# A change to a kernel

A Trainium2 kernel in Tile. Each change is traced through the code before it is run; then its result is given, and at the end why.

## The inputs

From the reference program:

~~~python
kernel_name = 'mk_gnn_preln_d1_gnn_r16_14283c'
_drawn_inputs = setup_inputs
def setup_inputs(seed: int=0):
    np.random.seed(seed)
    _w = jnp.asarray
    def _rec_inputs():
        import jax
        import jax.numpy as jnp
        _gk = jax.random.key(seed)
        x = -0.000202 + 1 * jax.random.normal(jax.random.fold_in(_gk, 1), (6250, 128), jnp.float32)
        src = jax.random.randint(jax.random.fold_in(_gk, 2), (200000,), 0, 6250, jnp.int32)
        dst = jnp.minimum((6250 * jax.random.uniform(jax.random.fold_in(_gk, 3), (200000,)) ** 2.0).astype(jnp.int32), 99999)
        _o = jnp.argsort(dst, stable=True)
        src = src[_o]
        dst = dst[_o]
        return (x, src, dst)
    x, src, dst = _rec_inputs()
    def _L0_gnn_setup():
        import jax, jax.numpy as jnp
        import numpy as np
        N = 3125
        E = 50000
        DIN = 128
        H = 256
        DOUT = 128
        NEG_SLOPE = 0.01
        def _lin(key, din, dout):
            return jax.random.normal(key, (din, dout), jnp.float32) * (1.0 / np.sqrt(din))
        def _sage_conv(x, src, dst, Wl, bl, Wr):
            agg = jax.ops.segment_max(x[src], dst, num_segments=x.shape[0])
            agg = jnp.where(jnp.isfinite(agg), agg, 0.0)
            return agg @ Wl + bl + x @ Wr
        key = jax.random.key(seed)
        ks = jax.random.split(key, 10)
        return {'x': jax.random.normal(ks[0], (N, DIN), jnp.float32), 'edge_index': jax.random.randint(ks[1], (2, E), 0, N, dtype=jnp.int64), 'Wl1': _lin(ks[2], DIN, H), 'bl1': jnp.zeros((H,), jnp.float32), 'Wr1': _lin(ks[3], DIN, H), 'Wl2': _lin(ks[4], H, H), 'bl2': jnp.zeros((H,), jnp.float32), 'Wr2': _lin(ks[5], H, H), 'Wl3': _lin(ks[6], H, DOUT), 'bl3': jnp.zeros((DOUT,), jnp.float32), 'Wr3': _lin(ks[7], H, DOUT)}
    _L0_gnn_all = _L0_gnn_setup()
    _L0_gnn_in = {k: v for k, v in _L0_gnn_all.items() if k in ('Wl1', 'bl1', 'Wr1', 'Wl2', 'bl2', 'Wr2', 'Wl3', 'bl3', 'Wr3')}
    del _L0_gnn_all
    return {'x': x, 'src': src, 'dst': dst, 'L0_gnn_Wl1': _L0_gnn_in['Wl1'], 'L0_gnn_bl1': _L0_gnn_in['bl1'], 'L0_gnn_Wr1': _L0_gnn_in['Wr1'], 'L0_gnn_Wl2': _L0_gnn_in['Wl2'], 'L0_gnn_bl2': _L0_gnn_in['bl2'], 'L0_gnn_Wr2': _L0_gnn_in['Wr2'], 'L0_gnn_Wl3': _L0_gnn_in['Wl3'], 'L0_gnn_bl3': _L0_gnn_in['bl3'], 'L0_gnn_Wr3': _L0_gnn_in['Wr3']}
def setup_inputs(seed=0):
    import zlib
    import numpy as np
    out = dict(_drawn_inputs(seed))
    spreads = {'L0_gnn_bl1': (0.0, 0.27), 'L0_gnn_bl2': (0.0, 0.1), 'L0_gnn_bl3': (0.0, 0.285)}
    factors = {}
    for name, (base, spread) in spreads.items():
        noise = np.random.default_rng([zlib.crc32(name.encode()), seed]).standard_normal(out[name].shape)
        drawn = base * np.exp(spread * noise) if base else spread * noise
        out[name] = jnp.asarray(drawn.astype(out[name].dtype))
    for name, factor in factors.items():
        out[name] = (out[name] * factor).astype(out[name].dtype)
    return out
~~~

## The kernel

This version passes the check below. Parts that the changes do not touch are left out, as marked.

~~~python
import itertools
from contextlib import ExitStack
import concourse.bass as bass
import concourse.tile as tile
from concourse import mybir
from concourse._compat import with_exitstack
from concourse.masks import make_identity
F32 = mybir.dt.float32
F32R = mybir.dt.float32r
BF16 = mybir.dt.bfloat16
I32 = mybir.dt.int32
I16 = mybir.dt.int16
# ... lines 13 to 22 left out
CUT = 64
# ... lines 24 to 33 left out
NEAR, FIRST, MID, HI = 20, 30, 18, 11
# ... lines 35 to 39 left out
HOT, HOTS, MORE = 1024, 6, 1
# ... lines 41 to 43 left out
def kernel_body(ctx: ExitStack, tc: tile.TileContext, x, src, dst,
# ... lines 45 to 55 left out
    REST = E - FULL * T
# ... lines 57 to 62 left out
    WIDE = list(range(VT, HI))
    NARROW = list(range(FIRST, NT)) + list(range(MID, FIRST)) + list(range(HI, MID))
    NW, NN = len(WIDE), len(NARROW)
    BOTH = NEAR + FIRST - MID
    GROUPS = (
# ... lines 68 to 73 left out
    PLANES = [units + (EXTRA if k == 1 else []) for k, units in enumerate(GROUPS)]
    LISTS = ([("n", i) for i in range(NEAR)],) + GROUPS[1:]
# ... lines 76 to 78 left out
    TILES = [[tile_of(u) for u in units] for units in LISTS]
    NL = len(LISTS)
    assert all(len(CAPS[k]) == len(LISTS[k]) and CAPS[k][0] < DEEP[k] for k in range(NL))
# ... lines 82 to 87 left out
    ring = main.enter_context(tc.tile_pool(name="ring", bufs=1))
    fields = ExitStack()
    edge = fields.enter_context(tc.tile_pool(name="edge", bufs=1, side="right"))
    tables = [dram.tile([NT * P + 1, f], F32, name=f"table{i}") for i, f in enumerate(widths)]
# ... lines 92 to 94 left out
    pairs = [None] + [
        [dram.tile([P, 2, 2, f], F32, name=f"pair{i}_{g}") for g in range(NG)]
        for i, f in enumerate(widths) if i
    ]
    across = [None] + [dram.tile([NT, P, f], F32, name=f"across{i}") for i, f in enumerate(widths) if i]
    best = {
        (f, k): dram.tile([len(LISTS[k]) * P + 2, f], F32, name=f"best{f}_{k}")
        for f in (D, H) for k in range(NL)
# ... lines 103 to 105 left out
    ODD = [sum(w == "w" for w, _ in units) for units in PLANES]
    IW = [(len(units) + ODD[k]) * P for k, units in enumerate(PLANES)]
    idx = [dram.tile([NG, IW[k]], U8, name=f"idx{k}") for k in range(len(GROUPS))]
    DW = [2 * len(units) * P for units in PLANES]
    FW = [DW[k] // (2 if k else 1) for k in range(len(GROUPS))]
    OW = [n * P for n in ODD]
    far = [dram.tile([P, NG, FW[k]], U8, name=f"far{k}") for k in range(len(GROUPS))]
    picks = [dram.tile([len(LISTS[k]) * P, DEEP[k]], I16, name=f"picks{k}") for k in range(NL)]
# ... lines 114 to 168 left out
    before = const.tile([P, P], F32, name="before")
    nc.vector.tensor_scalar(before, iota_f, part_f, None, op0=OP.is_gt)
# ... lines 171 to 307 left out
    def row(u):
        w, i = u
        if w == "n":
            n = WINDOW[i >= NEAR]
            o, at = rows_n[:, i, :n], at_i[:, NARROW[i] : NARROW[i] + 1]
        elif i < NW:
            o, at = rows_w[:, i, :], at_i[:, WIDE[i] : WIDE[i] + 1]
        else:
            o, at = rows_w[:, i, :CUT], pos_i[:, i - NW : i - NW + 1]
        nc.gpsimd.indirect_dma_start(
            out=o, out_offset=None, in_=singly, in_offset=bass.IndirectOffsetOnAxis(ap=at, axis=0)
# ... lines 319 to 343 left out
    jobs = []
    for n in range(len(BLOCKS) + 2):
        for s, back in ((0, 0), (1, 1), (2, 1), (3, 2)):
            if 0 <= n - back < len(BLOCKS):
                jobs.append((stages[s], BLOCKS[n - back]))
    for stage, b in jobs[:4]:
        stage(b)
    rest = jobs[4:]
    for i in range(NEAR):
        window(ORDER[i])
        while rest and len(jobs) - 4 - len(rest) <= i * (len(jobs) - 4) / 17:
            stage, b = rest.pop(0)
# ... lines 356 to 365 left out
    ell = [keep.tile([P, len(LISTS[k]), DEEP[k]], I16, name=f"ell{k}") for k in range(NL)]
    end_i = [keep.tile([P, len(LISTS[k])], I32, name=f"end_i{k}") for k in range(NL)]
    picked = [edge.tile([P, len(LISTS[k]), DEEP[k]], I16, name=f"picked{k}") for k in range(NL)]
    to_i = [edge.tile([P, len(LISTS[k])], I32, name=f"to_i{k}") for k in range(NL)]
    left_n = [edge.tile([P, len(LISTS[k])], F32, name=f"left_n{k}") for k in range(NL)]
    down = [const.tile([P, DEEP[k] + 1], F32, name=f"down{k}") for k in range(NL)]
    lim = [const.tile([P, DEEP[k]], F32, name=f"lim{k}") for k in range(NL)]
    def list_consts():
        for k in range(NL):
            m = DEEP[k]
            nc.vector.tensor_scalar(down[k], iota_f[:, : m + 1], -1.0, float(m), op0=OP.mult, op1=OP.add)
            most = [P * sum(c >= v for c in CAPS[k]) for v in range(m, 0, -1)]
# ... lines 378 to 396 left out
    def repeated(seen, b, J):
# ... lines 398 to 400 left out
        while d < J:
# ... lines 402 to 413 left out
    def flag_rows(us, S):
        n, W = len(us), width_of(us)
        r = rows_of(us)
        wide = us[0][0] == "w"
        J = CUT if wide else CB
        b = S(3, I32, n, J)
        if wide:
# ... lines 421 to 437 left out
        if wide and us[0][1] >= NW:
# ... lines 439 to 443 left out
            x = rows_of([("x", i - NW) for _, i in us])
# ... lines 445 to 454 left out
    def pick_rows(k, i0, us, S):
        n, W, most = len(us), width_of(us), DEEP[k]
        m = min(most, NARROWLY[k]) if us[0][0] == "n" else most
        whole = S(0, F32, n, W)
        nc.vector.tensor_copy(whole, rows_of(us)[:, :, :W])
        top = S(2, F32, n, m)
        for i in range(n):
            for o in range(0, m, 8):
                nc.vector.max(out=top[:, i, o : o + 8], in_=whole[:, i, :])
                if o + 8 < m:
                    nc.vector.match_replace(
                        out=whole[:, i, :], in_to_replace=top[:, i, o : o + 8], in_values=whole[:, i, :], imm_value=0.0
                    )
        nc.vector.tensor_scalar(picked[k][:, i0 : i0 + n, :m], top, -float(LEAF), 0.0, op0=OP.add, op1=OP.max)
        there = S(0, F32, n, m)
        nc.vector.tensor_scalar(there, top, float(LEAF), None, op0=OP.is_ge)
# ... lines 471 to 477 left out
    def rank_rows(k, S, pool):
        n, V = len(LISTS[k]), DEEP[k] + 1
# ... lines 480 to 497 left out
        at = pool.tile([P, len(LISTS[0])], F32, tag="rank_f", name="rank_f")
        nc.vector.reduce_sum(at[:, :n], run.rearrange("p v n -> p n v"), axis=AX.X)
        at_r = pool.tile([P, len(LISTS[0])], I32, tag="rank_i", name="rank_i")
        nc.vector.tensor_scalar(at_r[:, :n], at[:, :n], -1.0, None, op0=OP.add)
        lo = pool.tile([P, len(LISTS[0])], I32, tag="rank_lo", name="rank_lo")
# ... lines 503 to 505 left out
        has = pool.tile([P, len(LISTS[0])], F32, tag="rank_h", name="rank_h")
        nc.vector.tensor_scalar(has[:, :n], left_n[k], 0.0, None, op0=OP.is_gt)
        nc.vector.scalar_tensor_tensor(at[:, :n], to_i[k], -float(n * P), has[:, :n], op0=OP.add, op1=OP.mult)
        i = 0
        while i < n:
            w, j = LISTS[k][i]
            us = [(w, j)]
            while i + len(us) < n and LISTS[k][i + len(us)] == (w, j + len(us)) and not (w == "w" and j + len(us) == NW):
                us.append((w, j + len(us)))
            if not (w == "w" and j >= NW):
                nc.vector.tensor_scalar(has[:, : len(us)], count_of(us), 0.0, None, op0=OP.is_le)
                nc.vector.tensor_add(at[:, i : i + len(us)], at[:, i : i + len(us)], has[:, : len(us)])
            i += len(us)
        nc.vector.tensor_scalar(end_i[k], at[:, :n], float(n * P), None, op0=OP.add)
        nc.vector.tensor_tensor(sums[:, 0, : V - 1], p[:, 1, : V - 1], lim[k], op=OP.is_gt)
        nc.vector.reduce_sum(over[:, k : k + 1], sums[:, 0, : V - 1], axis=AX.X)
    sent = {k: [] for k in range(NL)}
    gap_t = const.tile([P, 1], F32, name="gap_t")
    def send_row(k, i):
        nc.gpsimd.memset(gap_t, 0.0)
        s = nc.gpsimd.indirect_dma_start(
            out=picks[k], out_offset=bass.IndirectOffsetOnAxis(ap=to_i[k][:, i : i + 1], axis=0),
            in_=picked[k][:, i, :], in_offset=None,
        )
        for j in sent[k]:
            tc.declare_no_dep(s.ins, j.ins, reason="rows are disjoint")
        sent[k].append(s)
    def load_ell(k):
        n = len(LISTS[k])
        nc.sync.dma_start(ell[k], picks[k].rearrange("(p q) m -> p q m", q=n))
    last_i = keep.tile([P, VT], I32, name="last_i")
    mask_v = keep.tile([P, NV * P], BF16, name="mask_v")
    def virtual():
# ... lines 539 to 548 left out
        nc.tensor.matmul(v_p, before, nrow, start=True, stop=False)
# ... lines 550 to 576 left out
        for c in range(VT):
# ... lines 578 to 581 left out
            sels.append(sel)
# ... lines 583 to 616 left out
    def window_check():
        for i, (c0, c1, n) in enumerate(
# ... lines 619 to 623 left out
    def expand(us, J, g0, s, least, S):
# ... lines 625 to 632 left out
        while w % 4 == 0 and w > 8:
# ... lines 634 to 640 left out
    def lookups(us, least, s, pool, tags=("v", "v8")):
        n = len(us)
        wide = us[0][0] == "w"
        v = pool.tile([P, n, NG], BF16, tag=tags[0], name="v", bufs=1 + (tags[0] == "v"))
        nc.vector.scalar_tensor_tensor(v, least, float(P if wide else 2 * P), least, op0=OP.is_lt, op1=OP.mult)
# ... lines 646 to 649 left out
        while i < n:
            k = next(k for k, units in enumerate(PLANES) if us[i] in units)
            m = 1
            while i + m < n and m < 8 and us[i + m] in PLANES[k]:
# ... lines 654 to 659 left out
            at = PLANES[k].index(us[i]) + (ODD[k] if s or us[i][0] != "w" else 0)
            nc.sync.dma_start(idx[k][:, at * P : (at + m) * P], part)
# ... lines 662 to 675 left out
    def load_layer(i, keep_in, pool):
        wr.append(load_w((Wr1, Wr2, Wr3)[i], f"wr{i + 1}", keep_in))
        wl.append(load_w((Wl1, Wl2, Wl3)[i], f"wl{i + 1}", keep_in))
        bias.append(load_b((bl1, bl2, bl3)[i], f"b{i + 1}", keep_in))
# ... lines 680 to 690 left out
        bias3.append(t)
    sizes = (2400, 1200, 1200, 1200)
    scratch = [
        first.tile([P, n], F32, tag=tag, name=f"scratch{i}", bufs=1 + (i == 0))
        for i, (n, tag) in enumerate(zip(sizes, ("pr0", "hs0", "hs1", "hTb0")))
# ... lines 696 to 708 left out
    L0 = LISTS[0]
# ... lines 710 to 722 left out
    for i in range(len(L0)):
        send_row(0, i)
    load_ell(0)
# ... lines 726 to 728 left out
    for layer in range(3):
        nc.sync.dma_start(tables[layer][0:1, :], floor[:, : widths[layer]])
    for (f, k), s in best.items():
        n = len(LISTS[k]) * P
        nc.sync.dma_start(s[n : n + 1, :], floor[:, :f])
        nc.sync.dma_start(s[n + 1 :, :], zeros[:, :f])
    for f, s in joined.items():
        nc.sync.dma_start(s[NV * P :, :], zeros[:, :f])
    def halves(layer, a, h):
        F = widths[layer]
# ... lines 739 to 748 left out
    def keep_halves(layer, a, h, pr):
        F = widths[layer]
# ... lines 751 to 759 left out
    RING = 8
    def chunks(layer, k):
        n = 8 if widths[layer] == P else 4
        units = PLANES[k]
        for w in "wnx":
            us = [i for i, u in enumerate(units) if u[0] == w]
# ... lines 766 to 769 left out
    def load_idx(layer, k, g):
        w = DW[k] if layer else IW[k]
        assert stored[k] == IW[k]
        if k == NL - 1:
# ... lines 774 to 783 left out
    def load_pair(layer, sweep, g):
        F = widths[layer]
        at = pair_of(layer, g)
        if layer == 0:
            pr = work.tile([P, 2, 2, F], F32R, tag="pair", name="pair_sb", bufs=PAIRS)
            nc.sync.dma_start(pr.bitcast(F32), at)
# ... lines 790 to 792 left out
        for s in range(2):
            pr = work.tile([P, 2, F], F32R, tag="pair", name="pair_sb", bufs=PAIRS)
            nc.sync.dma_start(pr.bitcast(F32), at[:, s, :, :])
            pair_q[layer, sweep, g].append(pr)
    def parts_of(k):
        units = PLANES[k]
        for w in "wnx":
            us = [i for i, u in enumerate(units) if u[0] == w]
            for i0 in range(0, len(us), HOT // P):
                yield us[i0], len(us[i0 : i0 + HOT // P]) * P
    hots, gone, slots, turn_o = {}, {}, {}, [0]
    def one_hot(layer, k, g, c, w, s):
        t, of = idx_q[layer, k, g], 0
        tag = hot_tag()
        pool, n = (work, HOTS) if tag == "hot" else (later, MORE)
        hot = pool.tile([P, HOT], F32R, tag=tag, name="hot", bufs=n)
        slots.setdefault(tag, []).append((layer, k, g, c, s))
        turn_o[0] += 1
        if layer == 0:
            at = of + (c + (ODD[k] if s or PLANES[k][c][0] != "w" else 0)) * P
        elif k == 0:
            at = of + 2 * c * P + s * w
        else:
            at = of + c * P + s * FW[k]
        d = t[:, at : at + w]
        if k and s and layer == 0:
            nc.vector.tensor_scalar(hot[:, :w], d, beyond, None, op0=OP.is_equal)
        else:
            if layer == 0 or k and s:
                away = work.tile([P, HOT], U8, tag="away", name="away", bufs=3)[:, :w]
# ... lines 823 to 836 left out
    def products(step, s, p):
        layer, k, g, (_, w, c, odd_u) = step
        alone = odd_u is not None
# ... lines 840 to 843 left out
        for b in range(0, w, 512):
            bw = min(512, w - b)
            o = (c - c0) * P + b
            for kk in range(K):
                to = p[:, kk, :bw] if K == 2 else p[:, b // 512, :bw]
                for i in range(2):
                    nc.tensor.matmul(
                        to, pr[:, i, kk * P : (kk + 1) * P], hot[:, o : o + bw],
                        start=((alone or s == 0) and i == 0), stop=((alone or s == 1) and i == 1),
                    )
        if c * P + w == c0 * P + pw:
            del hots[layer, k, g, c0, s]
            gone[layer, k, g, c0, s] = here_now[0] + (layer == 0)
    def maxima(step, s, p, acc):
        layer, k, g, (c, w, _, odd_u) = step
# ... lines 859 to 862 left out
        if g == NG - 1 and c == step[3][2] and (odd_u is None or s == 0):
# ... lines 864 to 866 left out
    class Listed:
        def __init__(self, layer, k):
            self.layer, self.k = layer, k
            self.F = widths[layer]
            self.B = 4 * H // self.F
            self.to = best[self.F, k]
            self.seq = [(q, j) for q, m in enumerate(CAPS[k]) for j in range(m)]
            self.n = 4
            self.tiles, self.lets = {}, {}
        def release(self, t):
            q, j = self.seq[t]
            if j % self.n:
                return
            assert here_now[0] >= listed_at[self.k]
            n = min(self.n, CAPS[self.k][q] - j)
            self.lets[q, j // self.n] = let = ring.tile([P, 4], I32, tag="let", name="let", bufs=14)
            nc.scalar.activation(let[:, :n], ell[self.k][:, q, j : j + n], AF.Identity, scale=1.0)
        def gather(self, t):
            q, j = self.seq[t]
            b, i = divmod(j, self.B)
            if i == 0:
                self.tiles[q, b] = ring.tile([P, self.B, self.F], F32, tag="g", name="g", bufs=RING)
            if j % self.n == self.n - 1 or j == CAPS[self.k][q] - 1:
                let = self.lets.pop((q, j // self.n))
            else:
                let = self.lets[q, j // self.n]
            nc.gpsimd.indirect_dma_start(
                out=self.tiles[q, b][:, i, :], out_offset=None, in_=tables[self.layer],
                in_offset=bass.IndirectOffsetOnAxis(ap=let[:, j % self.n : j % self.n + 1], axis=0),
            )
        def maximum(self, t):
            q, j = self.seq[t]
            b, i = divmod(j, self.B)
            m = CAPS[self.k][q]
            if i < self.B - 1 and j < m - 1:
                return
            base = self.tiles[q, 0]
            if b:
                g = self.tiles.pop((q, b))
                nc.vector.tensor_max(base[:, : i + 1, :], base[:, : i + 1, :], g[:, : i + 1, :])
            if j == m - 1:
                w = min(m, self.B)
                while w > 1:
# ... lines 910 to 912 left out
                n = len(LISTS[self.k])
# ... lines 914 to 916 left out
    class Node:
        def __init__(self, layer, k, i, acc):
            self.layer, self.k, self.i, self.acc = layer, k, i, acc
            self.a = i if k is None else TILES[k][i]
# ... lines 921 to 923 left out
        def fetch(self):
            layer, a = self.layer, self.a
            if self.k is None:
                of, at = joined[self.F], last_i[:, a : a + 1]
            else:
                of, at = best[self.F, self.k], end_i[self.k][:, self.i : self.i + 1]
            self.agg = node.tile([P, H], F32, tag="agg", name="agg", bufs=4)
            nc.gpsimd.indirect_dma_start(
                out=self.agg[:, : self.F], out_offset=None, in_=of, in_offset=bass.IndirectOffsetOnAxis(ap=at, axis=0),
            )
            self.hT = node.tile([P, 2, P], F32, tag="hT_in", name="hT_in", bufs=4)
            nc.sync.dma_start(self.hT[:, : self.K, :].rearrange("p k f -> p (k f)"), across_of(layer, a))
            if layer == 2:
                n = min(R, N - a * R)
                self.xt = later.tile([P, D], F32, tag="xt", name="xt", bufs=4)
                for p0, p1 in ((0, min(n, 112)), (112, n)):
                    if p1 > p0:
                        nc.sync.dma_start(self.xt[p0:p1, :], x[a * R + p0 : a * R + p1, :])
        def merge(self):
            K = self.K
            aT_p = psum.tile([P, K, P], F32, tag="tr", name="aT_p")
            for i in range(K):
                nc.tensor.transpose(aT_p[:, i, :], self.agg[:, i * P : (i + 1) * P], ident)
            self.m = node.tile([P, 2, P], F32, tag="mz", name="mz", bufs=2)
            if self.k is None or self.i >= len(GROUPS[self.k]):
                nc.vector.tensor_copy(self.m[:, :K, :], aT_p)
            else:
                o = self.i * P
                nc.vector.tensor_max(self.m[:, :K, :], self.acc[:, :K, o : o + P], aT_p)
        def linear(self):
            layer, a, K, FO = self.layer, self.a, self.K, self.FO
            z_p = psum.tile([P, FO], F32, tag="z", name="z_p")
            nc.tensor.matmul(z_p, ones_b, bias3[layer], start=True, stop=False)
            for i in range(K):
                nc.tensor.matmul(z_p, self.hT[:, i, :], wr[layer][:, i, :], start=False, stop=False)
            for i in range(K):
                nc.tensor.matmul(z_p, self.m[:, i, :], wl[layer][:, i, :], start=False, stop=(i == K - 1))
            self.s = s = node.tile([P, H], F32, tag="s", name="s", bufs=2)
            nc.scalar.copy(s[:R, :FO], z_p[:R, :])
        def rows(self):
            layer, a, FO, s = self.layer, self.a, self.FO, self.s
            if layer < 2:
                self.h = h = h_ts[turn_h[0] % len(h_ts)]
                turn_h[0] += 1
                nc.vector.scalar_tensor_tensor(h[:R, :FO], s[:R, :FO], SLOPE, s[:R, :FO], op0=OP.mult, op1=OP.max)
                nc.sync.dma_start(tables[layer + 1][1 + a * P : 1 + (a + 1) * P, :], h)
                return
            n = min(R, N - a * R)
            nc.vector.scalar_tensor_tensor(s[:R, :FO], s[:R, :FO], SLOPE, s[:R, :FO], op0=OP.mult, op1=OP.max)
            nc.vector.tensor_add(s[:n, :FO], s[:n, :FO], self.xt[:n, :])
            for p0, p1 in ((0, min(n, 112)), (112, n)):
                if p1 > p0:
                    nc.sync.dma_start(out[a * R + p0 : a * R + p1, :], s[p0:p1, :FO])
        def turn(self):
            if self.layer < 2:
                self.pr = halves(self.layer + 1, self.a, self.h)
        def rest(self):
            if self.layer < 2:
                keep_halves(self.layer + 1, self.a, self.h, self.pr)
    class Joined:
        def __init__(self, layer, acc):
            self.layer, self.acc = layer, acc
            self.F = widths[layer]
            self.K = self.F // P
            self.agg = {}
        def fetch(self, v):
            self.agg[v] = node.tile([P, H], F32, tag="agg", name="agg_v", bufs=4)
            nc.gpsimd.indirect_dma_start(
                out=self.agg[v][:, : self.F], out_offset=None, in_=best[self.F, 1],
                in_offset=bass.IndirectOffsetOnAxis(ap=end_i[1][:, v : v + 1], axis=0),
            )
        def merge(self, v):
            K = self.K
            aT_p = psum.tile([P, K, P], F32, tag="tr", name="vT_p")
            for i in range(K):
                nc.tensor.transpose(aT_p[:, i, :], self.agg[v][:, i * P : (i + 1) * P], ident)
            a = self.acc[:, :K, v * P : (v + 1) * P]
            nc.vector.tensor_max(a, a, aT_p)
        def scan(self, i):
            a = self.acc[:, i, : NV * P]
            nc.vector.tensor_tensor_scan(a, mask_v, a, -BIG, op0=OP.min, op1=OP.max)
        def send(self, v):
            K, F = self.K, self.F
            p = psum.tile([P, K, P], F32, tag="tr", name="jT_p")
            for i in range(K):
                nc.tensor.transpose(p[:, i, :], self.acc[:, i, v * P : (v + 1) * P], ident)
            t = node.tile([P, H], F32, tag="s", name="joined_v", bufs=2)
# ... lines 1011 to 1017 stand in the diff
        for ks in SWEEPS[layer]:
            for g in range(NG - 1, -1, -1):
                kinds = [[], []]
                for k in ks:
                    for c0, w in parts_of(k):
                        part = [c for c in chunks(layer, k) if c0 <= c[2] < c0 + w // P]
                        kinds[part[0][3] is None].append([(layer, k, g, c) for c in part])
                dealt = []
                for j, parts in enumerate(kinds):
                    done, whole = 0, sum(len(part) for part in parts)
                    for part in parts:
                        dealt.append(((done + len(part) / 2) / whole, j, part))
                        done += len(part)
                for _, _, part in sorted(dealt, key=lambda d: d[:2]):
                    steps += part
            for k in ks:
                ends_at[layer, k] = len(steps)
    begins.append(len(steps))
    agenda = {}
    def plan(t, rank, f):
        agenda.setdefault((t, rank), []).append(f)
    LET, TURN, MAXIMA, ROWS, REST, LINEAR, MERGE, SOONER, GATHER, FETCH = range(10)
    LEAD = 2
    accs = {}
    def S_acc(i, dt, a, b):
# ... lines 1043 to 1048 stand in the diff
        for part in [list(p) for _, p in itertools.groupby(us, key=lambda u: u[0])]:
            chores.append((2.5, lambda part=part: mask_rows(part, S_acc)))
            chores.append((len(part) * (1 if part[0][0] == "w" else .6), lambda part=part: flag_rows(part, S_acc)))
            for i in range(0, len(part), 4):
# ... lines 1053 to 1064 stand in the diff
            def part(g0=g0):
                if g0 == 0:
                    got[0] = made.tile([P, len(us), NG], I16, tag="least", name="least", bufs=2)
# ... lines 1068 to 1094 stand in the diff
    rows_at = 1
    early_list = Listed(0, 0)
    for layer in range(3):
        b0, end = begins[layer], begins[layer + 1]
        lists_ = [early_list if (layer, k) == (0, 0) else Listed(layer, k) for k in range(NL)]
        early = 0 if layer else EARLY
        turn = ends_at[layer, 2] - DELAY[layer]
        whens = []
        t0, t1 = max(b0 + 2, rows_at), end - 1 - SOON
        alone = len(SWEEPS[layer][-1]) == 1
        items = [(k, t) for k in range(NL) for t in range(len(lists_[k].seq))]
        if alone:
            own = [(3, t) for t in range(len(lists_[3].seq))]
            later_n = len(items) * (t1 - turn) / (t1 - t0)
            heads = [t for t, (_, j) in enumerate(lists_[3].seq) if j == 0]
            cut = min(heads, key=lambda t: abs(len(own) - t - later_n))
            mid = next(i for i, (k, _) in enumerate(items) if k == 2)
            items = items[:mid] + own[:cut] + [q for q in items if q[0] == 2] + own[cut:]
            parted = len(items) - (len(own) - cut)
        for part, t0, t1 in (((items[:parted], t0, turn), (items[parted:], turn, t1)) if alone else ((items, t0, t1),)):
            total = [0.0]
            for t in range(t0, t1):
                total.append(total[-1] + (WIDER[layer] if steps[t][3][3] is not None else 1.0))
            n = len(part) - early
            whens += [None] * early
            early, t = 0, 0
            for i in range(n):
# ... lines 1122 to 1127 stand in the diff
            if whens[i] is None:
                at = 1 + i // 8
            else:
                plan(max(whens[i] - LEAD, 0), LET, lambda li=li, t=t: li.release(t))
                plan(whens[i], GATHER, lambda li=li, t=t: li.gather(t))
                at = max(at, whens[i] + (SOON if k == NL - 1 and not (alone and i < parted) else DELAY[layer]))
            plan(at, MAXIMA, lambda li=li, t=t: li.maximum(t))
            done_at[k] = at
        gap = (2, 3, 3)[layer]
        late = 0
        def begin(key, make):
            def f():
                accs[key] = make()
                accs[key].fetch()
            return f
        def stages(ta, key, make, after=(3, 4, 5, 6)):
            plan(ta, FETCH, begin(key, make))
            for d, rank, stage in (
                (after[0], MERGE, "merge"), (after[1], LINEAR, "linear"),
                (after[2], ROWS if after[2] > after[1] else SOONER, "rows"), (after[3], TURN, "turn"), (after[3], REST, "rest"),
            ):
                plan(ta + d, rank, lambda stage=stage: getattr(accs[key], stage)())
        for k in range(NL):
            t0 = max(ends_at[layer, k], done_at[k] + gap) + 1
            if k == 1:
                key = (layer, "joined")
                def start(key=key, layer=layer):
                    accs[key] = Joined(layer, accs[layer, 1])
                plan(t0, MAXIMA, start)
                for v in range(NV):
                    plan(t0 + v // 2, FETCH, lambda key=key, v=v: accs[key].fetch(v))
                    plan(t0 + 2 + v // 2, MERGE, lambda key=key, v=v: accs[key].merge(v))
                for i in range(widths[layer] // P):
                    plan(t0 + 6, MERGE, lambda key=key, i=i: accs[key].scan(i))
                for v in range(NV):
                    plan(t0 + 8 + v // 2, TURN, lambda key=key, v=v: accs[key].send(v))
                nodes = [
                    ((layer, None, a), lambda layer=layer, a=a: Node(layer, None, a, None)) for a in range(VT)
                ]
                t0 += 14
            else:
                nodes = [
                    ((layer, k, "node", i), lambda layer=layer, k=k, i=i: Node(layer, k, i, accs[layer, k]))
                    for i in range(len(TILES[k]) - 1, -1, -1)
                ]
            t0 = max(t0, late + 1)
            last = layer == 2 and k == NL - 1
            every = 1 if last or layer == 0 or k in (1, 3) or ends_at[layer, k] == end else 2
            for j, (key, make) in enumerate(nodes):
                stages(t0 + every * j, key, make, (2, 3, 3, 4) if last else (3, 4, 5, 6))
            late = t0 + every * (len(nodes) - 1)
        rows_at = late + 6
    order = []
    for layer, k, g, _ in steps:
        q = (layer, sweep_of[layer, k], g)
        if not order or order[-1] != q:
            order.append(q)
    at_pair = {q: i for i, q in enumerate(order)}
    at_step = {}
    for i, (layer, k, g, (_, w, c, _)) in enumerate(steps):
        at_step.setdefault((layer, k, g, c), i)
    jobs_h = []
    for i, (layer, sweep, g) in enumerate(order):
        for k in SWEEPS[layer][sweep]:
            for c, w in parts_of(k):
                for s in range(2):
                    jobs_h.append((at_step[layer, k, g, c], i, (layer, k, g, c, w, s)))
    jobs_h.sort(key=lambda j: j[0])
    loaded, paired = [0], [0]
    def load_until(i):
        def tiles(j):
            ks = SWEEPS[order[j][0]][order[j][1]]
            return len([k for k in ks if k < NL - 1]), len([k for k in ks if k == NL - 1])
        while loaded[0] < len(order):
            used = [sum(x) for x in zip(*(tiles(j) for j in range(i, loaded[0] + 1)))]
            if used[0] > IDX or used[1] > IDX3:
                return
            layer, sweep, g = order[loaded[0]]
            for k in SWEEPS[layer][sweep]:
                load_idx(layer, k, g)
            loaded[0] += 1
    def pair_until(i):
        while paired[0] < len(order):
            if sum(1 + (order[j][0] > 0) for j in range(i, paired[0] + 1)) > PAIRS:
                return
            load_pair(*order[paired[0]])
            paired[0] += 1
    def make_hots(t, most):
        while jobs_h and most and jobs_h[0][0] <= t + LOOK and hot_free(t):
            most -= 1
            _, i, job = jobs_h.pop(0)
# ... lines 1219 to 1222 left out
    for t in range(EARLY):
        soon.release(t)
        soon.gather(t)
# ... lines 1226 to 1232 left out
    work = main.enter_context(tc.tile_pool(name="work", bufs=1))
    making = ExitStack()
    made = making.enter_context(tc.tile_pool(name="made", bufs=1, side="right"))
    acc_t = [work.tile([P, 2, n * P], F32, name=f"acc{i}") for i, n in enumerate((NP + len(GROUPS[3]), NV + len(GROUPS[2])))]
# ... lines 1237 to 1240 left out
    for t in range(max(max(agenda)[0] + 1, len(steps) + 1)):
        here = None
        here_now[0] = t
        if t == begins[1]:
# ... lines 1245 to 1247 left out
            open_later.append(later)
            for i in (1, 2):
                load_layer(i, later, later)
        if t < len(steps):
            st = steps[t]
            layer, k, g, _ = st
# ... lines 1254 to 1261 left out
        act(LET, TURN)
        make_hots(t, 1 if t else HOTS)
        if before_:
            p = psum.tile([P, 2, 512], F32, tag="pg", name="pg", bufs=3)
            products(before_[0], 0, p)
            if before_[0][3][3] is not None:
                maxima(before_[0], 0, p, accs[before_[0][:2]])
                p = psum.tile([P, 2, 512], F32, tag="pg", name="pg", bufs=3)
        act(MAXIMA, ROWS, REST, LINEAR, MERGE, SOONER, GATHER, FETCH)
# ... lines 1271 to 1290 left out
def general_path(tc, psum, dram, const, x, src, dst, wl, wr, bias, ones, ident, iota_f, part_f, upto, out):
# ... lines 1292 to 1297 left out
    REST = E - FULL * T
    with tc.tile_pool(name="all", bufs=1) as edges, tc.tile_pool(name="each", bufs=2) as work:
# ... lines 1300 to 1350 left out
        with tc.For_i(0, T, 1) as t:
# ... lines 1352 to 1364 left out
            at = work.tile([P, 3], F32, name="g_at")
            nc.vector.tensor_tensor(s[:, :NA], at_p, oa, op=OP.mult)
            nc.vector.reduce_sum(at[:, 0:1], s[:, :NA], axis=AX.X)
# ... lines 1368 to 1371 left out
            nc.vector.reduce_sum(at[:, 1:2], s2, axis=AX.X)
            pos = work.tile([P, 1], I32, name="g_pos")
            nc.vector.tensor_add(pos, at[:, 0:1], at[:, 1:2])
# ... lines 1375 to 1400 left out
        for j, t in enumerate((0, T - 1)):
# ... lines 1402 to 1416 left out
        tables = [dram.tile([NA * P, f], F32, name=f"g_table{i}") for i, f in enumerate((D, H, H))]
        states = [dram.tile([P * T, f], F32, name=f"g_states{i}") for i, f in enumerate((D, H, H))]
# ... lines 1419 to 1440 left out
        for layer in range(3):
            F = tables[layer].shape[1]
# ... lines 1443 to 1477 left out
            for a in range(NA):
# ... lines 1479 to 1488 left out
                for v, w in ((hp, wr[layer]), (agg, wl[layer])):
# ... lines 1490 to 1494 left out
                    for k in range(K):
                        nc.tensor.matmul(z_p, vT[:, k, :], w[:, k, :], start=False, stop=(v is agg and k == K - 1))
# ... lines 1497 to 1515 left out
def kernel(**inputs):
# ... lines 1517 to 1523 left out
    for name in _INS:
        a = _np.ascontiguousarray(inputs[name])
        arrays[f"in_{name}_dram"] = a
        args.append(
            nc.dram_tensor(f"in_{name}_dram", a.shape, _mybir.dt.from_np(a.dtype), kind="ExternalInput").ap()
        )
    for i, (shape, dtype) in enumerate(_OUTS):
        dt = _mybir.dt.from_np(_np.dtype(dtype))
        args.append(nc.dram_tensor(f"out_{i}_dram", shape, dt, kind="ExternalOutput").ap())
# ... lines 1533 to 1537 left out
~~~

## The check

Each version is built for the chip and then run in the instruction-level simulator with its race detector on. The run must end, and the outputs must be finite and agree with the reference within bounds. A version can fail by a data race, a semaphore race, a deadlock, NaN or inf, wrong values, a read of memory that it has not written, or a refusal by the build. The simulator fills memory that was never written with NaN and refuses most reads of bytes that still belong to an earlier tile. Tile gives a tile its slot at its first write; tiles of one tag take their slots in the order in which the code first writes them, while other ready work may be reordered; a deadlock over slots is found when the kernel is built.

## Change 1, to the kernel above

~~~diff
--- before.py
+++ after.py
@@ -1011,7 +1011,7 @@
             nc.scalar.copy(t[:, :F], p.rearrange("p k f -> p (k f)"))
             nc.sync.dma_start(joined[F][v * P : (v + 1) * P, :], t[:, :F])
     steps, begins, ends_at = [], [], {}
-    SWEEPS = {0: ((0,), (1,), (2, 3)), 1: ((0, 1), (2, 3)), 2: ((0, 1), (2,), (3,))}
+    SWEEPS = {0: ((0,), (1,), (2,), (3,)), 1: ((0, 1), (2,), (3,)), 2: ((0, 1), (2,), (3,))}
     sweep_of = {(layer, k): i for layer in range(3) for i, ks in enumerate(SWEEPS[layer]) for k in ks}
     for layer in range(3):
         begins.append(len(steps))
@@ -1043,6 +1043,7 @@
         return view(acc_t[i // 2][:, 1, i % 2 * 12 * P :], dt, a, b)
     chores = []
     here_now, listed_at = [0], {0: 0}
+    sends_at, HOLD = {}, 3
     def late_rows(k):
         us = LISTS[k]
         i0 = 0
@@ -1053,12 +1054,7 @@
                 chores.append((7, lambda k=k, i0=i0 + i, p=part[i : i + 4]: pick_rows(k, i0, p, S_acc)))
             i0 += len(part)
         chores.append((7, lambda: rank_rows(k, S_acc, made)))
-        for i in range(0, len(us), 4):
-            chores.append((0, lambda i=i: [send_row(k, j) for j in range(i, min(i + 4, len(us)))]))
-        def load():
-            load_ell(k)
-            listed_at[k] = here_now[0]
-        chores.append((0, load))
+        sends_at[len(chores) - 1] = k
     def late_lookups(us, s):
         got = {}
         for g0 in range(0, NG, BATCH):
@@ -1068,27 +1064,51 @@
                 expand(us, CB if us[0][0] == "n" else CUT, g0, s, got[0], S_acc)
             chores.append((.7 * len(us), part))
         chores.append((2, lambda: lookups(us, got[0], s, made)))
-    late_rows(1)
+    for k in range(1, NL):
+        late_rows(k)
+    n_rows = len(chores)
     late_lookups(LISTS[1], 0)
     late_lookups(LISTS[1], 1)
     late_lookups(EXTRA, 0)
     n_soon = len(chores)
-    late_rows(2)
     for s in range(2):
         late_lookups(LISTS[2][:NW], s)
     rest2 = LISTS[2][NW:]
     cuts = -(-len(rest2) // 8)
     for i in range(cuts):
         late_lookups(rest2[len(rest2) * i // cuts : len(rest2) * (i + 1) // cuts], 0)
-    late_rows(3)
     late_lookups(LISTS[3], 0)
-    def spread(jobs, t0, t1):
-        whole, done = sum(c for c, _ in jobs), 0.0
-        for c, f in jobs:
-            plan(t0 + int((t1 - t0) * done / whole), MAXIMA, f)
+    PACE = 1.35
+    work_at = [0.0] * len(steps)
+    listed_from = {0: 0}
+    def send(k):
+        for j in range(len(LISTS[k])):
+            send_row(k, j)
+        load_ell(k)
+        listed_at[k] = here_now[0]
+    def spread(n0, n1, t0, t1):
+        whole, done = sum(c for c, _ in chores[n0:n1]), 0.0
+        for n in range(n0, n1):
+            c, f = chores[n]
+            t = t0 + int((t1 - t0) * done / whole)
+            plan(t, MAXIMA, f)
+            work_at[t] += c
             done += c
-    spread(chores[:n_soon], 0, 40)
-    spread(chores[n_soon:], 40, 82)
+            if n in sends_at:
+                k = sends_at[n]
+                plan(t + HOLD, MAXIMA, lambda k=k: send(k))
+                listed_from[k] = t + HOLD
+    spread(0, n_rows, 0, 29)
+    spread(n_rows, n_soon, 29, 58)
+    spread(n_soon, len(chores), 58, 108)
+    begun = [0.0]
+    for t in range(begins[1]):
+        _, k, _, (_, w, _, odd_u) = steps[t]
+        wide = odd_u is not None
+        share = w / HOT
+        by_act = share * (4.2 if k == 0 else 2.1)
+        by_dve = share * ((2.4 if wide else 1.2) + (.8 if k else 0)) + work_at[t] + .5
+        begun.append(begun[-1] + max(by_act, by_dve, share * 2.4) + .3)
     DELAY = (8, 6, 6)
     SOON = 4
     WIDER = (1.0, 1.25, 1.25)
@@ -1122,6 +1142,22 @@
                 while total[t + 1] <= total[-1] * i / n:
                     t += 1
                 whens.append(t0 + t)
+        if layer == 0:
+            clock, at = 0.0, 1
+            free = {k: t + 3 + int(PACE * len(LISTS[k]) / 4) for k, t in listed_from.items()}
+            busy = {}
+            for k in range(1, NL):
+                busy[listed_from[k]] = PACE * len(LISTS[k])
+            for i, (k, t) in enumerate(items):
+                if whens[i] is None:
+                    continue
+                at = max(at, free[k] + LEAD if k else 1)
+                clock = max(clock, begun[at])
+                while at < t1 - 1 and begun[at + 1] <= clock:
+                    at += 1
+                    clock += busy.pop(at, 0.0)
+                whens[i] = at
+                clock += PACE
         done_at, at = [0] * NL, 0
         for i, (k, t) in enumerate(items):
             li = lists_[k]
~~~

### Trace

**Step 1. The diff, hunk by hunk.**
- `SWEEPS`: layer 0 goes from `(2, 3)` to `(2,), (3,)`, and layer 1 likewise. This touches `steps`, `ends_at`, `sweep_of`, `order`, pair and idx prefetch, and `alone`.
- `sends_at, HOLD = {}, 3` is a new host dict and constant.
- `late_rows`: the `send_row` and `load_ell` chores are removed. The index of the `rank_rows` chore is recorded.
- Chore order: rows of lists 1, 2, 3 now come first, then the lookups of 1, `EXTRA`, 2, 3. Scratch is `S_acc` on plane 1 of `acc_t`, plus pool `made`.
- `spread` takes index ranges, with windows 0–29, 29–58 and 58–108. `send(k)` is planned `HOLD` steps after its rank. `begun` is a host-side time estimate.
- Layer 0 `whens` are rewritten from that estimate. This moves ring tags `let` (14) and `g` (8).

**Step 2. Sweeps.** Does splitting (2, 3) lose or duplicate steps? Each `k` still runs `g` from NG-1 to 0 over the same chunks, and `ends_at[layer, k] = len(steps)` follows each sweep. The step total per layer is unchanged. Every `(layer, k, g, c)` key of `at_step` stays unique. Pairs are keyed `pair_q[layer, sweep, g]`, so the extra sweep loads its own copies, one `load_pair` per entry of `order`, bounded by `PAIRS`. Closed by `order.append(q)`, which appends once per (layer, sweep, g).

**Step 3. Idx prefetch.** `tiles(j)` for a (2,) entry gives (1, 0) and for a (3,) entry (0, 1). Where (2, 3) gave (1, 1), no count exceeds what it was against `IDX` and `IDX3`. The loop returns before exceeding either, so the slot demand is within the bufs.

**Step 4. `alone` in layers 0 and 1.** `turn = ends_at[layer, 2] - DELAY[layer]` now lies before `end`, as layer 2 already has it. `mid` finds the first k = 2 item. `items[:mid]` holds k = 0 and k = 1; then come `own[:cut]`, all of list 2, and `own[cut:]`. Each list's items appear once and in rising `t`. The early items are the first of k = 0, so `whens += [None] * early` still matches them. The tuple of parts is built before the loop rebinds `t1`; after the last part `t1` is again `end - 1 - SOON`.

**Step 5. Moved sends.** Does `send(k)` read `picked[k]` and `to_i[k]` after they are written? `rank_rows` is planned at t under MAXIMA, and the sends at t + 3 under MAXIMA. The pick chores of that list have smaller indices, hence planned steps no later. `picked`, `to_i` and `ell` are separate tiles per k, so ranking list 2 or 3 in between overwrites nothing of list 1. `load_ell(k)` is coded after all of the list's scatters, and Tile records the DRAM dependency. The `declare_no_dep` calls remain only between scatters of one list, not against the load. The 3-step distance is performance only.

**Step 6. Lambda capture.** `plan(t + HOLD, MAXIMA, lambda k=k: send(k))` binds k. Inside `late_rows` the rank lambda reads that call's own k. The later `for t in range(begins[1])` rebinding k in the outer body does not alter either.

**Step 7. First release of each list.** `release` asserts `here_now[0] >= listed_at[self.k]`, and a missing key would stop the build. Suppose `listed_from[k]` = L. Then `free[k]` = L + 3 + int(1.35·len/4), and a gather has `at >= free[k] + LEAD`. The release is planned at `at - 2`, which is at least L + 3, so although LET runs before MAXIMA in a step, `send` ran at least three steps earlier. Lists 1 to 3 all have an entry, since each `late_rows` stored its rank index and `spread(0, n_rows, ...)` covers them. `at` never falls, so the order within a list holds.

**Step 8. Bounds of the estimate.** `begun` has `begins[1] + 1` entries. `at + 1` is read only while `at < t1 - 1`, below `begins[1]`. `at = max(at, free[k] + LEAD)` starts from L of at most 29 + 3, plus a few steps. `work_at` has `len(steps)` entries and `spread` indexes it below 108. No index escapes unless layer 0 were very short, and the old schedule already ran chores to 82.

**Step 9. Ring slots.** Can faster gathers jam `g`? With F = 128, B = 8, so eight slots hold 64 rows. A step of about 6 µs carries 4 or 5 gathers at PACE 1.35, so DELAY 8 keeps some 36 rows, about five tiles, plus a base. In a costly step more appear, but a gather waiting for a slot waits on a maximum whose inputs are all earlier gathers in code. That maximum does not need the waiting gather, and ready work may be reordered, so no cycle forms. `let` needs one tile per 4 rows over `LEAD` = 2 steps, well below 14. A pile-up at `t1 - 1` would also wait only on earlier gathers.

**Step 10. Scratch lifetime.** `S_acc` uses plane 1 of `acc_t`. Layer 0 has K = 1, so its maxima, `merge` and `scan` use plane 0. Chores end before step 108, and sends by about 32. Layer 1 writes plane 1 only from `begins[1]`. Its exact number hangs on `GROUPS`, which is left out; four sweeps of NG pairs make it plausibly above 108.

**Step 11. Lookups against their readers.** `load_idx` asserts `stored[k] == IW[k]`. List 1's planes now complete by 58 where they completed by 40, and the k = 1 sweep's first idx load must be coded later than that. The length of sweep 0 depends on `GROUPS[0]`, left out. With 17 or more units it is three chunks per g, so near 75 steps, and 58 fits; with 16 or fewer it is near 50 and the assertion would fire. Planes of k = 2 finish somewhere inside 58–108, and those of k = 3, last in the chores, are first read later than those of k = 2. The printed lines do not settle this; they show no violation either. A late one would stop the build rather than corrupt data.

**Step 12. Node stages.** k = 2 nodes of layer 0 now start at `ends_at[0, 2] + 1`, earlier than `end`. In layer 1, k = 2 takes `every = 2`, as layer 2 does. `max(t0, late + 1)` keeps the lists in sequence, and `rows_at = late + 6` still delays the next layer's table gathers past the last `rows` at +5. Pair rows for the next layer are produced no later for k = 3.

**Step 13. Weighing.** Arithmetic is unchanged: maxima are insensitive to order, and each product group keeps its start and stop flags. The riskiest new access is the list release after the postponed send, closed by `at = max(at, free[k] + LEAD if k else 1)`. The remaining exposure is the `stored[k] == IW[k]` assertion under the later windows, whose deciding constants are hidden; next is a slot jam. The forecast is a pass.

Verdict before the run: it passes the check (chance of passing: 70 in 100).

### Result

The version deadlocked.

~~~text
DeadlockException: Deadlock detected!
Tile g_3204 (needed by I-3207, InstDMACopy from kernel.py::893) is waiting for a slot of tag 'g' (without tag= or offset=, a tile's tag is its name) of pool 'ring' (bufs=8); all of that tag's slots are held by g_2709, g_2782, g_2792, g_2824, g_2831, g_2897, g_2901, g_3143.
If the tiles on a line above must be live at the same time, raise bufs= for their tag or give some of them another tag.
  line 1569, in kernel: with _tile.TileContext(nc) as tc:
~~~

## Trying a fix

The message has g_3204, whose gather is I-3207, waiting while eight g tiles fill bufs=8. `gather` opens a tile per (q, b), so a short last block takes a whole slot, and base (q, 0) stays until the list row ends. The rewritten `whens` puts step time / PACE rows into a step, inflated by `work_at`, while maxima stay DELAY = 8 steps behind. Step 9 divided rows by eight and capped nothing; a ninth tile is likely coded before the maxima that free the first (CAPS is left out). A repair must put freeing maxima before that gather. Doing it in `gather` keeps the new times, needs no space and covers every layer. The same burst can overrun the 14 `let` slots through LEAD, so early releases stop at 13, leaving one for the next gather.

~~~diff
--- before.py
+++ after.py
@@ -759,4 +759,5 @@
         nc.vector.memset(hT[:, :, R:], 0.0)
     RING = 8
+    ring_q, ring_n = [], [0, 0]
     def chunks(layer, k):
         n = 8 if widths[layer] == P else 4
@@ -874,8 +875,9 @@
             self.n = 4
             self.tiles, self.lets = {}, {}
-        def release(self, t):
+        def release(self, t, most=13):
             q, j = self.seq[t]
-            if j % self.n:
+            if j % self.n or ring_n[1] >= most:
                 return
+            ring_n[1] += 1
             assert here_now[0] >= listed_at[self.k]
             n = min(self.n, CAPS[self.k][q] - j)
@@ -886,7 +888,15 @@
             b, i = divmod(j, self.B)
             if i == 0:
+                while ring_n[0] >= RING:
+                    li, s = ring_q[0]
+                    li.maximum(s)
+                ring_n[0] += 1
                 self.tiles[q, b] = ring.tile([P, self.B, self.F], F32, tag="g", name="g", bufs=RING)
+            ring_q.append((self, t))
+            if (q, j // self.n) not in self.lets:
+                self.release(t, 14)
             if j % self.n == self.n - 1 or j == CAPS[self.k][q] - 1:
                 let = self.lets.pop((q, j // self.n))
+                ring_n[1] -= 1
             else:
                 let = self.lets[q, j // self.n]
@@ -896,4 +906,7 @@
             )
         def maximum(self, t):
+            if (self, t) not in ring_q:
+                return
+            ring_q.remove((self, t))
             q, j = self.seq[t]
             b, i = divmod(j, self.B)
@@ -904,6 +917,8 @@
             if b:
                 g = self.tiles.pop((q, b))
+                ring_n[0] -= 1
                 nc.vector.tensor_max(base[:, : i + 1, :], base[:, : i + 1, :], g[:, : i + 1, :])
             if j == m - 1:
+                ring_n[0] -= 1
                 w = min(m, self.B)
                 while w > 1:
~~~

In code order at most eight g tiles and fourteen let tiles are live, and each early maximum reads only gathers coded before it. A planned maximum that already ran returns at once, so each row is folded once, and results reach `best` no later than planned. No space is added. The remaining risk is another tag, such as agg or hot, that this first stop hid, or a hidden line that relies on planned maxima. Chance of passing: 72 in 100.

The patched version passed the check.

The pass, not on a chip, bears out that code order over the slots of `g` was the fault; the short blocks remain a guess at `CAPS`, a base's last use lies in lines 914 to 916, which are left out, and the `let` cap was not tried alone. The patch cures it, giving up the fixed delay in bursts. "DELAY = 8" omits `SOON = 4` for list 3 from `parted`. "must put freeing maxima" is too strong: the message itself offers more slots, which could also serve if the space allows.

## Why change 1 failed

The rule is that a tile of a full tag gets its slot only after an earlier tile's last use, so the build is sure to get past that point where the use is coded before the new tile's first write. A later-coded maximum is not sure to be reached, since it may wait for work coded behind the waiting gather. Before change 1, the even spacing `total[t + 1] <= total[-1] * i / n` likely kept the openings within the ring.

On a chip. The build stops while the instructions are being ordered, so no program exists and nothing reaches a chip.

The trace in hindsight. Step 9 failed. It asked the right question, then closed it with "keeps some 36 rows, about five tiles, plus a base". `self.seq` restarts `j` for every `q`, so the count depends on list widths, not on rows alone.

The step further claimed "no cycle forms" because "ready work may be reordered". The message contradicts the claim. Its last sentence, that a pile-up "would also wait only on earlier gathers", gives no protection either.

Step 11's worry about `assert stored[k] == IW[k]` did not occur: the deadlock is found after the Python body has been traced, so those assertions held. The patched version passes with the chore windows unchanged. Step 13 ranked that worry above the slot jam, which was the wrong order.

To carry over. When a change moves the first writes of a ring's tiles relative to their last uses, count tile openings, including short and long-held ones, and check that before each opening that would make more than `bufs` tiles live, the last reader of one of the live tiles is coded.
